# A change to a kernel

A Trainium2 kernel in raw Bass. Each change is traced through the code before it is run; then its result is given, and at the end why.

## The inputs

From the reference program:

~~~python
kernel_name = 'mk_gnn_preln_d4_gnn_r32_91e867'
~~~

The reference program's inputs, by name, type and shape:

~~~text
x: float32 [3125, 96]
src: int32 [100000]
dst: int32 [100000]
edge_attr_32: float32 [100000, 32]
edge_attr_96: float32 [100000, 96]
L1_gnn_W1: float32 [96, 96]
L1_gnn_b1: float32 [96]
L1_gnn_W2: float32 [96, 96]
L1_gnn_b2: float32 [96]
L1_gnn_W3: float32 [96, 96]
L1_gnn_b3: float32 [96]
L2_gnn_W1: float32 [96, 96]
L2_gnn_b1: float32 [96]
L2_gnn_W2: float32 [96, 96]
L2_gnn_b2: float32 [96]
L3_gnn_mW1: float32 [128, 96]
L3_gnn_mb1: float32 [96]
L3_gnn_mW2: float32 [96, 96]
L3_gnn_mb2: float32 [96]
L3_gnn_gW1: float32 [128, 96]
L3_gnn_gb1: float32 [96]
L3_gnn_gW2: float32 [96, 1]
L3_gnn_gb2: float32 [1]
L3_gnn_uW1: float32 [192, 96]
L3_gnn_ub1: float32 [96]
L3_gnn_uW2: float32 [96, 96]
L3_gnn_ub2: float32 [96]
L3_gnn_ln_g: float32 [96]
L3_gnn_ln_b: float32 [96]
~~~

## The kernel

This version passes the check below. Parts that the changes do not touch are left out, as marked.

~~~python
import concourse.bass as bass
from concourse import mybir
from contextlib import ExitStack
N = 3125
D = 96
DE = 32
E = 100000
NP = 125
NT = N // NP
EP = 128
GT = 8
NG = 98
ET = NG * GT
SUB = 4
NPAIR = ET // 2
CW = N + 3
BANK = 512
# ... lines 18 to 25 left out
SPAN = 64
# ... lines 27 to 31 left out
STEPS = 8191
WIN = 20
NW = -(-N // WIN)
WB = 4
WG = 12
# ... lines 37 to 53 left out
class Chain:
    def __init__(self, engine, sem):
        self.engine, self.sem, self.count = engine, sem, 0
    def __call__(self, instruction):
        self.count += 1
        instruction.then_inc(self.sem, 1)
        self.engine.wait_ge(self.sem, self.count)
# ... lines 61 to 82 left out
class Memory:
    def __init__(self, nc, ctx, stage):
        self.nc, self.ctx, self.stage = nc, ctx, stage
    def sb(self, name, shape, dt):
        return self.ctx.enter_context(self.nc.sbuf_tensor(f"{self.stage}_{name}", shape, dt))
    def ps(self, name, shape, dt):
        return self.ctx.enter_context(self.nc.psum_tensor(f"{self.stage}_{name}", shape, dt))
    def sem(self, name):
        return self.ctx.enter_context(self.nc.semaphore(f"{self.stage}_{name}"))
def count_edges(nc, g, x, src, dst, dst_groups):
    with ExitStack() as ctx:
# ... lines 94 to 97 left out
        iota = work[:, 5 * BANK:5 * BANK + WIN * NT]
# ... lines 99 to 118 left out
        before = low[:, 2600:2728]
# ... lines 120 to 134 left out
        loaded = m.sem("loaded"); made = m.sem("made"); chain = m.sem("chain")
# ... lines 136 to 144 left out
        def slot_parts(of, at):
            slot = within(nc, of.snap(at), BANK)
            return slot, [hot[i][:, bass.ds(slot, WIN * NT)] for i in range(2)], near[:, bass.ds(slot, 256)]
        def windows(of, i, n=WG, lows=False):
            row = wins[0:1, bass.ds(i * WROW, n + 1 + n if lows else n + 1)]
            _, got = nc.values_load_multi_w_load_instructions(
                row, engines=[of], min_val=0, max_val=NW * NPAIR,
                skip_runtime_bounds_check_because="the table is made on the chip from the numbers of pairs")
            return [v & PAIRS for v in got[0:n + 1]], got[n + 1:]
        @block.sync
        def _(sp):
# ... lines 156 to 160 left out
        def _(pool):
            nc.gpsimd.iota(first, [[WIN, NW]], base=0, channel_multiplier=0,
                           allow_small_or_imprecise_dtypes=True).then_inc(made, 1)
            nc.gpsimd.iota(last, [[WIN, NW]], base=WIN - 1, channel_multiplier=0,
                           allow_small_or_imprecise_dtypes=True).then_inc(made, 1)
            nc.gpsimd.iota(tile_no, [[1, GT]], base=0, channel_multiplier=GT,
                           allow_small_or_imprecise_dtypes=True).then_inc(made, 1)
# ... lines 168 to 171 left out
            nc.gpsimd.memset(zeros, 0.0).then_inc(made, 1)
            pool.wait_ge(placed, 4)
            nc.gpsimd.affine_select(out=ident[:, :], in_=ident[:, :], compare_op=ALU.not_equal, fill=1.0,
                                    base=0, pattern=[[-1, 128]], channel_multiplier=1).then_inc(made, 1)
            nc.gpsimd.affine_select(out=before, in_=before, compare_op=ALU.is_gt, fill=0.0,
                                    base=0, pattern=[[1, 128]], channel_multiplier=-1).then_inc(made, 1)
            nc.gpsimd.affine_select(out=starts, in_=starts, compare_op=ALU.is_gt, fill=0.0,
                                    base=0, pattern=[[1, NW + 1]], channel_multiplier=-1).then_inc(made, 1)
            nc.gpsimd.affine_select(out=starts_far, in_=starts_far, compare_op=ALU.is_gt, fill=0.0,
                                    base=-128, pattern=[[1, NW + 1]], channel_multiplier=-1).then_inc(made, 1)
            nc.gpsimd.iota(start_at[:, :], [[-WIN * NT, NW + 2]], base=0, channel_multiplier=0,
                           allow_small_or_imprecise_dtypes=True).then_inc(made, 1)
            nc.gpsimd.iota(iota, [[1, WIN * NT]], base=0, channel_multiplier=0,
                           allow_small_or_imprecise_dtypes=True).then_inc(made, 1)
            nc.gpsimd.iota(pairs2, [[1, 128], [0, 2]], base=0, channel_multiplier=0,
                           allow_small_or_imprecise_dtypes=True).then_inc(made, 1)
        @block.scalar
        def _(act):
# ... lines 190 to 192 left out
            def empty(w, b, wide, end, j=None):
                act.wait_ge(used, end + 2)
# ... lines 195 to 197 left out
                got = sums[0:NP, b, 0:WIN * NT].rearrange("p (t h) -> p h t", h=NT)[:, :, 0:wide]
                nc.scalar.activation(to, got, ACT.Copy).then_inc(emptied[b], 1)
# ... lines 200 to 202 left out
            with act.Fori(0, NW // WG) as i:
                bounds, _ = windows(mybir.EngineType.Activation, i)
                for j in range(WG):
                    empty(i * WG + j, j % WB, WIN, bounds[j + 1], j)
            bounds, _ = windows(mybir.EngineType.Activation, NW // WG, NW % WG)
            for j in range(NW % WG):
                w = NW - NW % WG + j
                empty(w, j % WB, min(WIN, N - w * WIN), bounds[j + 1])
# ... lines 211 to 213 left out
        def _(dve):
            link = Chain(dve, chain)
            dve.wait_ge(loaded, 64)
            dve.wait_ge(made, 11)
# ... lines 218 to 238 left out
            link(nc.vector.tensor_scalar(strides, strides, 1.0 / SPAN, 0.5 / SPAN - 0.5, ALU.mult, ALU.add))
# ... lines 240 to 269 left out
            got = wins_ps[0:1, 0:NW + 1]
            low_of = wins_ps[0:1, 160:160 + NW]
            for k in range(WG + 1):
                nc.vector.tensor_copy(table[:, 0:whole, k:k + 1],
                                      got[:, k:k + 1 + WG * (whole - 1)][:, ::WG].unsqueeze(2))
            nc.vector.tensor_copy(table[:, 0:whole, WG + 1:2 * WG + 1],
                                  low_of[:, 0:WG * whole].rearrange("a (w k) -> a w k", k=WG))
            nc.vector.tensor_copy(table[:, whole, 0:left + 1], got[:, WG * whole:NW + 1])
            link(nc.vector.tensor_copy(table[:, whole, left + 1:2 * left + 1], low_of[:, WG * whole:NW]))
            steps = g["steps"][:, :].rearrange("a (n k) -> a n k", k=4)
            bounds = steps_ps[0:1, 0:NG + 1].unsqueeze(2)
            nc.vector.tensor_copy(steps[:, :, 0:1], bounds[:, 0:NG, :])
            nc.vector.tensor_copy(steps[:, :, 1:2], bounds[:, 1:NG + 1, :])
            link(nc.vector.tensor_copy(steps[:, :, 2:3], steps_ps[0:1, 128:128 + NG].unsqueeze(2)))
            nc.vector.memset(g["counts"][:, :].rearrange("p (t w) -> p t w", w=CW)[:, :, N:CW], 0.0).then_inc(tables, 1)
# ... lines 285 to 288 left out
            def compare(w, j, begin, end, lo):
                nth = dve.snap(w + 1)
                dve.reg_mov(tile, lo)
                dve.reg_mov(upto, end)
                dve.wait_ge(shifted, nth)
                dve.sem_inc(begun, 1)
                with dve.Fori(begin, upto):
# ... lines 296 to 301 left out
                    nc.vector.tensor_scalar(hots[0], iota, codes[:, 0:ET][:, bass.ds(now, 1)], None,
# ... lines 303 to 307 left out
                    nc.vector.tensor_scalar(hots[1], iota, code, None, ALU.is_equal).then_inc(ready[1], 1)
            with dve.Fori(0, NW // WG) as i:
                bounds, lows = windows(mybir.EngineType.DVE, i, lows=True)
                for j in range(WG):
                    compare(i * WG + j, j, bounds[j], bounds[j + 1], lows[j])
            bounds, lows = windows(mybir.EngineType.DVE, NW // WG, NW % WG, lows=True)
# ... lines 314 to 321 left out
        def _(pe):
# ... lines 323 to 325 left out
            pe.wait_ge(made, 11)
            pe.wait_ge(parts, 1)
            for a, (w0, n) in enumerate(part_w):
                nc.tensor.transpose(wins_ps[0:n, 256 * a:256 * a + NG], lo_part[:, w0:w0 + n], ident[0:NG, 0:NG])
                end = nc.tensor.transpose(wins_ps[0:n, 256 * a + 128:256 * a + 128 + NG], hi_part[:, w0:w0 + n],
                                          ident[0:NG, 0:NG])
            end.then_inc(turned, 1)
# ... lines 333 to 346 left out
            def gather(nth, b, begin, end):
                pe.reg_mov(upto, end)
# ... lines 349 to 351 left out
                with pe.Fori(begin, upto):
# ... lines 353 to 361 left out
            with pe.Fori(0, NW // WG) as i:
                bounds, _ = windows(mybir.EngineType.PE, i)
                for j in range(WG):
                    gather(i * (WG // WB) + (j // WB + 1), j % WB, bounds[j], bounds[j + 1])
            bounds, _ = windows(mybir.EngineType.PE, NW // WG, NW % WG)
# ... lines 367 to 370 left out
            for m0 in range(NT):
                for k in range(NT):
                    at = k * CW + m0 * NP
                    end = nc.tensor.matmul(table_ps[:, m0:m0 + 1], g["counts"][0:NP, at:at + 128], ones[:, :],
                                           start=(k == 0), stop=(k == NT - 1))
            end.then_inc(degrees, 1)
def power_iterations(nc, g):
    with ExitStack() as ctx:
# ... lines 379 to 397 left out
        def _(act):
# ... lines 399 to 416 left out
        def _(dve):
# ... lines 418 to 478 left out
        def _(pe):
# ... lines 480 to 502 left out
def transpose_counts(nc, g, stage):
    with ExitStack() as ctx:
# ... lines 505 to 509 left out
        full = m.sem("full"); near_out = m.sem("near_out"); far_out = m.sem("far_out"); made = m.sem("made")
# ... lines 511 to 514 left out
        def _(dve):
            nc.vector.tensor_copy(ident[:, :], g["ident"][0:NP, 0:NP]).then_inc(made, 1)
            for c, (a, b, n) in enumerate(chunks):
                dve.wait_ge(full, c + 1)
                got = near[0:NP, c % 4, 0:512].rearrange("p (n w) -> p n w", w=128)[:, 0:n, 0:NP]
                if a is None:
                    for i in range(n):
                        last = nc.vector.tensor_copy(counts[:, b + i, (b + i) * NP:(b + i + 1) * NP], got[:, i, :])
                else:
                    last = nc.vector.tensor_copy(counts[:, b:b + n, a * NP:(a + 1) * NP], got)
                last.then_inc(near_out, 1)
        @block.scalar
        def _(act):
            for c, (a, b, n) in enumerate(chunks):
                if a is not None:
                    act.wait_ge(full, c + 1)
                    got = far[0:NP, c % 4, 0:512].rearrange("p (n w) -> p n w", w=128)[:, 0:n, 0:NP]
                    to = counts[:, a, b * NP:(b + n) * NP].rearrange("p (n w) -> p n w", w=NP)
                    nc.scalar.activation(to, got, ACT.Copy).then_inc(far_out, 1)
        @block.tensor
        def _(pe):
            pe.wait_ge(made, 1)
# ... lines 537 to 553 left out
def convolutions(nc, g, weights, biases):
    with ExitStack() as ctx:
# ... lines 556 to 572 left out
        def _(sp):
# ... lines 574 to 581 left out
        def _(act):
# ... lines 583 to 603 left out
        def _(dve):
# ... lines 605 to 608 left out
            for c in range(3):
                for q, (m0, n) in enumerate(GROUPS):
                    k = c * ngr + q
                    dve.wait_ge(mixed, k + 1)
                    got = sums[0:NP, 2 + q % 2, 0:n * 128].rearrange("p (n w) -> p n w", w=128)[:, :, 0:D]
                    nc.vector.tensor_tensor(t[:, m0:m0 + n, :], got, spread(dinv[:, m0:m0 + n], D),
# ... lines 615 to 641 left out
        def _(pe):
            for c in range(3):
# ... lines 644 to 658 left out
                    if c:
                        pe.wait_ge(passed, (c - 1) * ngr + q + 1)
                    if q >= 2:
                        pe.wait_ge(turned_out, k - 1)
                    for i in range(n):
                        last = nc.tensor.transpose(sums[0:D, q % 2, i * 128:i * 128 + NP], h[:, m0 + i, :],
                                                   g["ident"][0:NP, 0:NP])
                    last.then_inc(turned, 1)
                    if q >= 1:
                        mix(q - 1)
                mix(ngr - 1)
                for q, (m0, n) in enumerate(GROUPS):
                    k = c * ngr + q
                    if q >= 2:
                        pe.wait_ge(drained, k - 1)
                    if q == 0:
                        pe.wait_ge(value, (c + 1) * ngr)
                    for i in range(n):
                        for j in range(NT):
                            if q == 0 and i == 0 and j % 4 == 0:
                                pe.wait_ge(split, c * ngr + j // 4 + 1)
                            at = j * CW + (m0 + i) * NP
                            last = nc.tensor.matmul(sums[:, 4 * (q % 2) + i, 0:3 * D], counts[0:NP, at:at + 128],
                                                    parts[:, j, :], start=(j == 0), stop=(j == NT - 1))
                    last.then_inc(summed, 1)
def group_steps(nc, g, of, group):
    _, (begin, end, base) = nc.values_load_multi_w_load_instructions(
        g["steps"][0:1, group * 4:group * 4 + 3], engines=[of], min_val=0, max_val=NG * (N // SPAN + 1),
        skip_runtime_bounds_check_because="the table is made on the chip from node numbers up to N")
    return begin & STEPS, end & STEPS, base
def picked_tiles(group):
    first = group // 2 * WIDE
    return [(first, GT - 1)] if group % 2 == 0 else [(first + 1, GT - 2), (first + 2, GT - 1)]
class GateInputs:
    def __init__(self, nc, ctx, weights):
        m = Memory(nc, ctx, "pre")
        mw1, mb1, mw2, mb2, gw1, gb1, gw2, gb2, uw1, ub1, uw2, ub2, ln_g, ln_b = weights
        self.mw1, self.gw1 = mw1, gw1
        self.iota = m.sb("iota", [EP, N + SPAN], F32)
        self.dst_f = m.sb("dst_f", [EP, ET], F32)
        self.aggT = m.sb("aggT", [D + 1, N + SPAN], F32)
        self.hT = m.sb("hT", [D, N], F32)
        self.first = m.sb("first", [NP, 2, 4, 2 * D], F32)
        self.wh = m.sb("wh", [D, 2 * D], F32)
        self.we = m.sb("we", [4 * DE, 4 * 2 * D], F32)
        self.b1 = m.sb("b1", [NP, 2 * D], F32)
        self.gw2 = m.sb("gw2", [EP, D], F32)
        self.gb2 = m.sb("gb2", [EP, 1], F32)
        self.mw2 = m.sb("mw2", [D + 1, D], F32)
        self.uh = m.sb("uh", [D, D], F32)
        self.ua = m.sb("ua", [D, D], F32)
        self.ub1 = m.sb("ub1", [D, 1], F32)
        self.uw2 = m.sb("uw2", [D, D], F32)
        self.ub2 = m.sb("ub2", [NP, D], F32)
        self.scale = m.sb("scale", [NP, D], F32)
        self.shift = m.sb("shift", [NP, D], F32)
        self.loaded = m.sem("loaded"); self.we_cleared = m.sem("we_cleared"); self.agg_cleared = m.sem("agg_cleared")
        self.first_out = m.sem("first_out"); self.first_stored = [m.sem(f"first_stored{i}") for i in range(2)]
        self.table = nc.dram_tensor("first_rows", [N, 2 * D], F32, kind="Internal").ap()
        row = lambda v, n: v.unsqueeze(0).to_broadcast([n, v.shape[0]])
        self.loads = [(self.wh[:, 0:D], mw1[0:D, :]), (self.wh[:, D:2 * D], gw1[0:D, :]),
                      (self.b1[:, 0:D], row(mb1, NP)), (self.b1[:, D:2 * D], row(gb1, NP)),
                      (self.gw2[:, :], row(gw2.rearrange("d a -> (d a)"), EP)), (self.gb2[:, :], row(gb2, EP)),
                      (self.mw2[0:D, :], mw2), (self.mw2[D:D + 1, :], row(mb2, 1)),
                      (self.uh[:, :], uw1[0:D, :]), (self.ua[:, :], uw1[D:2 * D, :]),
                      (self.ub1[:, :], ub1.unsqueeze(1)), (self.uw2[:, :], uw2), (self.ub2[:, :], row(ub2, NP)),
                      (self.scale[:, :], row(ln_g, NP)), (self.shift[:, :], row(ln_b, NP))]
def message_layer(nc, g, src_rows, dst, edges, w1, b1, w2, b2, pre):
    with ExitStack() as ctx:
# ... lines 728 to 731 left out
        dst_f, iota, hT, first = pre.dst_f, pre.iota, pre.hT, pre.first
        rows = m.sb("rows", [EP, RING, GT, D], F32)
        edge = m.sb("edge", [EP, RING, GT, D], F32)
        onehot = m.sb("onehot", [EP, LAG, GT, SPAN], F32)
# ... lines 736 to 739 left out
        aggT = m.sb("aggT", [D, N + SPAN], F32)
# ... lines 741 to 747 left out
        total = [sums[0:D, b, 0:SPAN] for b in range(LAG)]
        got_rows = [sums[:, 2 + i, 0:3 * D] for i in range(WIDE)]
        wide = [sums[0:NP, b, 0:WIDE * EP] for b in (6, 7)]
        loaded = m.sem("loaded"); made = m.sem("made"); chain = m.sem("chain")
# ... lines 752 to 766 left out
        def _(sp):
# ... lines 768 to 781 left out
                if group >= RING:
                    sp.wait_ge(added, group - RING + 1)
                sp.dma_start(edge[:, r, :, :].rearrange("p k d -> p (k d)"),
                             edges[group, :, :]).then_inc(edge_ready[r], 16)
                c = group // 2 + 2
                if group % 2 == 0 and c < NG // 2:
                    load_row(c)
                if group == RING - 1:
                    for to, frm in pre.loads:
                        sp.dma_start(to, frm).then_inc(pre.loaded, 16)
                    sp.wait_ge(pre.we_cleared, 1)
                    for k in range(4):
                        at = 2 * D * k
                        sp.dma_start(pre.we[DE * k:DE * (k + 1), at:at + D],
                                     pre.mw1[D:D + DE, :]).then_inc(pre.loaded, 16)
                        sp.dma_start(pre.we[DE * k:DE * (k + 1), at + D:at + 2 * D],
                                     pre.gw1[D:D + DE, :]).then_inc(pre.loaded, 16)
            tiles = pre.table.rearrange("(t p) d -> p t d", p=NP)
            for q, (m0, n) in enumerate(GROUPS):
                sp.wait_ge(pre.first_out, q + 1)
                sp.dma_start(tiles[:, m0:m0 + n, :], first[:, q % 2, 0:n, :]).then_inc(pre.first_stored[q % 2], 16)
        @block.gpsimd
        def _(pool):
            nc.gpsimd.iota(node_no[:, :], [[NP, NT]], base=0, channel_multiplier=1,
                           allow_small_or_imprecise_dtypes=True).then_inc(numbered, 1)
            nc.gpsimd.iota(iota[:, :], [[1, N + SPAN]], base=0, channel_multiplier=0,
                           allow_small_or_imprecise_dtypes=True).then_inc(made, 1)
            nc.gpsimd.memset(aggT[:, N:N + SPAN], 0.0).then_inc(made, 1)
            pool.wait_ge(g["h_stored"], 16 * len(GROUPS))
            for group in range(NG):
                r = group % RING
                if group >= RING:
                    pool.wait_ge(rows_free, group - RING + 1)
                for k in range(GT - len(picked_tiles(group))):
                    at = group * GT + k
                    nc.gpsimd.indirect_dma_start(
                        out=rows[:, r, k, :], out_offset=None, in_=table,
                        in_offset=bass.IndirectOffsetOnAxis(ap=src_i[:, at:at + 1], axis=0),
                    ).then_inc(rows_ready[r], 16)
            nc.gpsimd.memset(pre.aggT[:, :], 0.0).then_inc(pre.agg_cleared, 1)
        @block.scalar
        def _(act):
            def widen(c):
                act.wait_ge(row_loaded[c % 2], 16 * (c // 2 + 1))
                if c >= 2:
                    act.wait_ge(picked, WIDE * (c - 1))
                nc.scalar.activation(wide[c % 2], src_row[:, c % 2, :], ACT.Copy).then_inc(widened, 1)
            nc.scalar.activation(parts[:, :, 0:D], h[:, :, :], ACT.Copy).then_inc(rounded, 1)
            widen(0)
            act.wait_ge(rest, 1)
            nc.scalar.activation(parts[:, :, D:2 * D], t[:, :, :], ACT.Copy).then_inc(rounded, 1)
            for q, (m0, n) in enumerate(GROUPS):
                act.wait_ge(turned, q + 1)
                nc.scalar.activation(aggT[:, m0 * NP:(m0 + n) * NP].rearrange("p (n w) -> p n w", w=NP),
                                     sums[0:D, 4 + q % 2, 0:n * 128].rearrange("p (n w) -> p n w", w=128)[:, :, 0:NP],
                                     ACT.Copy).then_inc(turned_out, 1)
            act.wait_ge(turned_out, len(GROUPS))
            widen(1)
            for group in range(NG):
                r = group % RING
                act.wait_ge(added, group + 1)
                nc.scalar.activation(rows[:, r, :, :], rows[:, r, :, :], ACT.Relu).then_inc(sent, 1)
                c = group // 2 + 2
                if group % 2 == 1 and c < NG // 2:
# ... lines 846 to 850 left out
                if q >= 2:
                    act.wait_ge(mixed, q - 1)
                nc.scalar.activation(hid[:, q % 2, 0:n * NP], sums[0:D, 2 + q % 2, 0:n * NP], ACT.Relu,
                                     bias=b1_sb[:, 0:1]).then_inc(hidden_out, 1)
            def turn_out(q):
                m0, n = GROUPS[q]
                act.wait_ge(hT_ready, q + 1)
                nc.scalar.activation(hT[:, m0 * NP:(m0 + n) * NP].rearrange("p (n w) -> p n w", w=NP),
                                     sums[0:D, 6 + q % 2, 0:n * 128].rearrange("p (n w) -> p n w", w=128)[:, :, 0:NP],
                                     ACT.Copy).then_inc(hT_out, 1)
            def root(q):
                m0, n = GROUPS[q]
                act.wait_ge(root_asked, q + 1)
                nc.scalar.activation(s[:, 2, m0:m0 + n], s[:, 1, m0:m0 + n], ACT.Sqrt).then_inc(root_done, 1)
            last_q = len(GROUPS)
            hide(0)
            for turn in range(last_q + 2):
                if turn + 1 < last_q:
                    hide(turn + 1)
                if turn >= 2:
                    turn_out(turn - 2)
                if turn < last_q:
                    root(turn)
        @block.vector
        def _(dve):
            link = Chain(dve, chain)
            nc.vector.memset(pre.we[:, :], 0.0).then_inc(pre.we_cleared, 1)
            def make_picks(group):
                c = group // 2
                dve.wait_ge(widened, c + 1)
                for i, k in picked_tiles(group):
                    if i >= WIDE:
                        dve.wait_ge(gathered, i - WIDE + 1)
                    at = i % WIDE * EP
                    source = wide[c % 2][:, at:at + EP].unsqueeze(1).to_broadcast([NP, NT, EP])
                    nc.vector.tensor_tensor(pick[:, i % WIDE, :, :], source, spread(node_no[:, :], EP),
                                            ALU.is_equal).then_inc(picked, 1)
            def take_rows(group):
                for i, k in picked_tiles(group):
                    dve.wait_ge(gathered, i + 1)
                    nc.vector.reduce_sum(rows[:, group % RING, k, :],
                                         got_rows[i % WIDE].rearrange("p (a d) -> p d a", d=D), AX
                                         ).then_inc(placed, 1)
            dve.wait_ge(rounded, 1)
            nc.vector.tensor_tensor(t[:, :, :], h[:, :, :], parts[:, :, 0:D], ALU.subtract).then_inc(rest, 1)
            dve.wait_ge(numbered, 1)
            make_picks(0)
            dve.wait_ge(rounded, 2)
            nc.vector.tensor_tensor(parts[:, :, 2 * D:3 * D], t[:, :, :], parts[:, :, D:2 * D],
                                    ALU.subtract).then_inc(split, 1)
            make_picks(1)
            dve.wait_ge(loaded, 80)
            dve.wait_ge(made, 2)
            link(nc.vector.tensor_copy(dst_f[:, :], dst_i[:, :]))
            dve.wait_ge(turned_out, len(GROUPS))
            def add_edges(group):
                turn, r = divmod(group, RING)
                dve.wait_ge(edge_ready[r], 16 * (turn + 1))
                by_dma = sum(GT - len(picked_tiles(i)) for i in range(r, group + 1, RING))
                dve.wait_ge(rows_ready[r], 16 * by_dma)
                dve.wait_ge(placed, picked_tiles(group)[-1][0] + 1)
                nc.vector.tensor_tensor(rows[:, r, :, :], rows[:, r, :, :], edge[:, r, :, :],
                                        ALU.add).then_inc(added, 1)
            def add_total(slot, nth):
                to = aggT[:, bass.ds(within(nc, dve.snap(stretch[slot]), N), SPAN)]
                upto = dve.snap(due[slot])
                dve.wait_ge(step_added, nth)
                dve.wait_ge(step_summed, upto)
                nc.vector.tensor_tensor(to, to, total[slot], ALU.add).then_inc(step_added, 1)
            def make_onehots(group):
                slot = group % LAG
                begin, end, base = group_steps(nc, g, mybir.EngineType.DVE, group)
                with dve.Fori(begin, end) as step:
                    add_total(slot, step + 1)
                    at = within(nc, base + (step - begin) * SPAN, N)
                    dve.reg_mov(stretch[slot], at)
                    dve.reg_mov(due[slot], step + 2)
                    nodes = iota[:, bass.ds(at, SPAN)].unsqueeze(1).to_broadcast([EP, GT, SPAN])
                    targets = dst_f[:, group * GT:(group + 1) * GT].unsqueeze(2).to_broadcast([EP, GT, SPAN])
                    nc.vector.tensor_tensor(onehot[:, slot, :, :], nodes, targets,
                                            ALU.is_equal).then_inc(onehot_ready, 1)
                if group >= LAG:
                    dve.sem_inc(rows_free, 1)
                return end
            stretch = [dve.alloc_register(f"msg_stretch{i}") for i in range(LAG)]
            due = [dve.alloc_register(f"msg_due{i}") for i in range(LAG)]
            for slot in range(LAG):
                dve.reg_mov(stretch[slot], N)
                dve.reg_mov(due[slot], 1)
                link(nc.vector.memset(total[slot], 0.0))
            for group in range(NG):
                take_rows(group)
                add_edges(group)
                steps = make_onehots(group)
                if group + 2 < NG:
                    make_picks(group + 2)
            for i in range(LAG):
                add_total((NG + i) % LAG, steps + (1 + i))
            dve.wait_ge(step_added, steps + (1 + LAG))
            dve.sem_inc(all_summed, 1)
            def norm_rows(q):
# ... lines 952 to 954 left out
                got = sums[0:NP, 4 + q % 2, 0:n * 128].rearrange("p (n w) -> p n w", w=128)[:, :, 0:D]
                nc.vector.tensor_tensor(v, got, b2_sb[:, :].unsqueeze(1).to_broadcast([NP, n, D]),
                                        ALU.add).then_inc(mixed_out, 1)
                dve.wait_ge(mixed_out, q + 1)
                link(nc.vector.scalar_tensor_tensor(out=v, in0=v, scalar=0.0, in1=h[:, m0:m0 + n, :],
                                                    op0=ALU.max, op1=ALU.add))
                link(nc.vector.tensor_tensor(to, to, v, ALU.add))
                normalize_relu(nc, link, root_asked, root_done, dve, to, h[:, m0:m0 + n, :], v,
                               s[:, :, m0:m0 + n], q + 1)
                dve.sem_inc(normed, 1)
            def bias_first(q):
                m0, n = GROUPS[q]
                dve.wait_ge(first_ready, q + 1)
                if q >= 2:
                    dve.wait_ge(pre.first_stored[q % 2], 16 * (q // 2))
                got = sums[0:NP, 0:2, :].rearrange("p b (a d) -> p (b a) d", d=256)
                nc.vector.tensor_tensor(first[:, q % 2, 0:n, :], got[:, 0:n, 0:2 * D],
                                        pre.b1[:, :].unsqueeze(1).to_broadcast([NP, n, 2 * D]),
                                        ALU.add).then_inc(pre.first_out, 1)
            dve.wait_ge(pre.loaded, 16 * (len(pre.loads) + 8))
            for turn in range(len(GROUPS) + 3):
                if turn < len(GROUPS):
                    norm_rows(turn)
                if turn >= 3:
                    bias_first(turn - 3)
        @block.tensor
        def _(pe):
            pe.sem_inc(step_summed, 1)
            pe.sem_inc(step_added, 1)
            for q, (m0, n) in enumerate(GROUPS):
                if q >= 2:
                    pe.wait_ge(turned_out, q - 1)
                for i in range(n):
                    last = nc.tensor.transpose(sums[0:D, 4 + q % 2, i * 128:i * 128 + NP], h[:, m0 + i, :],
                                               g["ident"][0:NP, 0:NP])
                last.then_inc(turned, 1)
            def gather_rows(group):
                for i, k in picked_tiles(group):
                    pe.wait_ge(picked, i + 1)
                    if i >= WIDE:
                        pe.wait_ge(placed, i - WIDE + 1)
                    for j in range(NT):
                        last = nc.tensor.matmul(got_rows[i % WIDE], pick[:, i % WIDE, j, :], parts[:, j, :],
                                                start=(j == 0), stop=(j == NT - 1))
                    last.then_inc(gathered, 1)
            pe.wait_ge(turned_out, len(GROUPS))
            pe.wait_ge(split, 1)
            gather_rows(0)
            gather_rows(1)
            for group in range(NG):
                begin, end, _ = group_steps(nc, g, mybir.EngineType.PE, group)
                pe.wait_ge(sent, group + 1)
                with pe.Fori(begin, end) as step:
                    pe.wait_ge(step_added, step + 2)
                    pe.wait_ge(onehot_ready, step + 1)
                    for k in range(GT):
                        last = nc.tensor.matmul(total[group % LAG], rows[:, group % RING, k, :],
                                                onehot[:, group % LAG, k, :],
                                                start=(k == 0), stop=(k == GT - 1))
                    last.then_inc(step_summed, 1)
                if group + 2 < NG:
                    gather_rows(group + 2)
            pe.wait_ge(all_summed, 1)
            pe.wait_ge(pre.loaded, 16 * (len(pre.loads) + 8))
            def hide(q):
                m0, n = GROUPS[q]
                if q >= 2:
                    pe.wait_ge(hidden_out, q - 1)
                nc.tensor.matmul(sums[0:D, 2 + q % 2, 0:n * NP], w1_sb[:, :], aggT[:, m0 * NP:(m0 + n) * NP],
                                 start=True, stop=True).then_inc(hidden, 1)
            def mix(q):
                pe.wait_ge(hidden_out, q + 1)
                if q >= 2:
                    pe.wait_ge(mixed_out, q - 1)
                for i in range(GROUPS[q][1]):
                    last = nc.tensor.matmul(sums[0:NP, 4 + q % 2, i * 128:i * 128 + D],
# ... lines 1031 to 1062 left out
def gated_layer(nc, g, pre, edges_T, out):
    with ExitStack() as ctx:
# ... lines 1065 to 1067 left out
        dst_f, iota, aggT, hT, we, loaded = pre.dst_f, pre.iota, pre.aggT, pre.hT, pre.we, pre.loaded
# ... lines 1069 to 1072 left out
        onehot = m.sb("onehot", [EP, LAG, GT, SPAN], F32)
# ... lines 1074 to 1082 left out
        total = [sums[0:D + 1, b, 0:SPAN] for b in (6, 7)]
        stored = m.sem("stored"); made = m.sem("made"); chain = m.sem("chain")
# ... lines 1085 to 1097 left out
        def _(sp):
# ... lines 1099 to 1111 left out
        def _(pool):
            nc.gpsimd.memset(passed[:, :, :, D:D + 1], 1.0).then_inc(made, 1)
# ... lines 1114 to 1131 left out
        def _(act):
# ... lines 1133 to 1139 left out
                if group >= 2:
                    act.wait_ge(gate_sum, group - 1)
                nc.scalar.activation(gated[:, group % 2, :, :], r[:, :, D:2 * D], ACT.Gelu).then_inc(gate_in, 1)
                if group >= KEPT:
                    act.wait_ge(group_done, group - KEPT + LAG + 1)
                nc.scalar.activation(passed[:, group % KEPT, :, 0:D], r[:, :, 0:D], ACT.Gelu).then_inc(rows_used, 1)
            def open_gates(group):
                act.wait_ge(gate_sum, group + 1)
                nc.scalar.activation(gate[:, group % 3, :], gate[:, group % 3, :], ACT.Tanh, scale=0.5,
                                     bias=gb2_sb[:, 0:1]).then_inc(gate_out, 1)
            for turn in range(NG + 1):
                if turn < NG:
                    activate(turn)
                if turn:
                    open_gates(turn - 1)
            for q, (m0, n) in enumerate(GROUPS):
                act.wait_ge(hidden, q + 1)
                if q >= 2:
                    act.wait_ge(mixed, q - 1)
                nc.scalar.activation(hid[:, q % 2, 0:n * NP], sums[0:D, q % 2, 0:n * NP], ACT.Gelu,
                                     bias=ub1_sb[:, 0:1]).then_inc(hidden_out, 1)
            act.wait_ge(root_asked, 1)
            nc.scalar.activation(s[:, 2, :], s[:, 1, :], ACT.Sqrt).then_inc(root_done, 1)
        @block.vector
        def _(dve):
            link = Chain(dve, chain)
            dve.wait_ge(loaded, 16 * LOADS)
            dve.wait_ge(made, 1)
            dve.wait_ge(pre.agg_cleared, 1)
            link(nc.vector.tensor_scalar(gb2_sb[:, :], gb2_sb[:, :], 0.5, None, ALU.mult))
            def add_edges(group):
                turn, r = divmod(group, RING)
                dve.wait_ge(rows_ready[r], 16 * GT * (turn + 1))
                dve.wait_ge(edge_mixed, group + 1)
                to = rows[:, r, :, :].rearrange("p k d -> p (k d)")
                b = 3 * (group % 2)
                products = sums[:, b:b + 3, :].rearrange("p b w -> p (b w)")
                nc.vector.tensor_tensor(to, to, products, ALU.add).then_inc(added, 1)
            def sum_gates(group):
                values = gated[:, group % 2, :, :]
                dve.wait_ge(gate_in, group + 1)
                nc.vector.tensor_tensor(values, values, gw2_sb[:, :].unsqueeze(1).to_broadcast([EP, GT, D]),
                                        ALU.mult).then_inc(weighed, 1)
                dve.wait_ge(weighed, group + 1)
                nc.vector.reduce_sum(gate[:, group % 3, :], values, AX).then_inc(gate_sum, 1)
            def add_total(slot, nth):
                to = aggT[:, bass.ds(within(nc, dve.snap(stretch[slot]), N), SPAN)]
                upto = dve.snap(due[slot])
                dve.wait_ge(step_added, nth)
                dve.wait_ge(step_summed, upto)
                nc.vector.scalar_tensor_tensor(out=to, in0=total[slot], scalar=0.5, in1=to,
                                               op0=ALU.mult, op1=ALU.add).then_inc(step_added, 1)
            def make_onehots(group):
                slot = group % LAG
                dve.wait_ge(gate_out, group + 1)
                begin, end, base = group_steps(nc, g, mybir.EngineType.DVE, group)
                with dve.Fori(begin, end) as step:
                    add_total(slot, step + 1)
                    at = within(nc, base + (step - begin) * SPAN, N)
                    dve.reg_mov(stretch[slot], at)
                    dve.reg_mov(due[slot], step + 2)
                    nodes = iota[:, bass.ds(at, SPAN)].unsqueeze(1).to_broadcast([EP, GT, SPAN])
                    targets = dst_f[:, group * GT:(group + 1) * GT].unsqueeze(2).to_broadcast([EP, GT, SPAN])
                    open_by = gate[:, group % 3, :].unsqueeze(2).to_broadcast([EP, GT, SPAN])
                    hot = onehot[:, slot, :, :]
                    nc.vector.tensor_tensor(hot, nodes, targets, ALU.is_equal).then_inc(onehot_made, 1)
                    dve.wait_ge(onehot_made, step + 1)
                    nc.vector.scalar_tensor_tensor(out=hot, in0=open_by, scalar=1.0, in1=hot,
                                                   op0=ALU.add, op1=ALU.mult).then_inc(onehot_ready, 1)
                dve.sem_inc(group_done, 1)
                return end
            stretch = [dve.alloc_register(f"stretch{i}") for i in range(LAG)]
            due = [dve.alloc_register(f"due{i}") for i in range(LAG)]
            dve.wait_ge(joined_out, 2)
            for slot in range(LAG):
                dve.reg_mov(stretch[slot], N)
                dve.reg_mov(due[slot], 1)
                link(nc.vector.memset(total[slot], 0.0))
            for turn in range(NG + 2):
                if turn < NG:
                    add_edges(turn)
                if 0 < turn <= NG:
                    sum_gates(turn - 1)
                if turn > 1:
                    steps = make_onehots(turn - 2)
            for i in range(LAG):
                add_total((NG + i) % LAG, steps + (1 + i))
            dve.wait_ge(step_added, steps + (1 + LAG))
            dve.sem_inc(all_summed, 1)
            dve.wait_ge(biased, 2)
            square = rows[0:NP, 0:2, :, :].rearrange("p r k d -> p (r k d)")[:, 0:NT * D].rearrange(
                "p (t d) -> p t d", d=D)
            total_of, var, root, inv, tmp = (s[:, i, :] for i in range(5))
            for q, (m0, n) in enumerate(GROUPS):
                v, d, sq = (a[:, m0:m0 + n, :] for a in (t, h, square))
                dve.wait_ge(mixed, q + 1)
                got = sums[0:NP, 2 + q % 2, 0:n * 128].rearrange("p (n w) -> p n w", w=128)[:, :, 0:D]
                nc.vector.tensor_tensor(v, got, v, ALU.add).then_inc(mixed_out, 1)
                dve.wait_ge(mixed_out, q + 1)
                link(nc.vector.reduce_sum(total_of[:, m0:m0 + n], v, AX))
                link(nc.vector.scalar_tensor_tensor(out=d, in0=spread(total_of[:, m0:m0 + n], D), scalar=-1.0 / D,
                                                    in1=v, op0=ALU.mult, op1=ALU.add))
                link(nc.vector.tensor_tensor(sq, d, d, ALU.mult))
                link(nc.vector.reduce_sum(var[:, m0:m0 + n], sq, AX))
            link(nc.vector.tensor_scalar(var, var, 1.0 / D, EPS, ALU.mult, ALU.add))
            inverse_root(nc, link, root_asked, root_done, dve, var, root, inv, tmp, 1)
            for m0, m1 in CHUNKS:
                d, wide = h[:, m0:m1, :], [NP, m1 - m0, D]
                link(nc.vector.tensor_tensor(d, d, spread(inv[:, m0:m1], D), ALU.mult))
                link(nc.vector.tensor_tensor(d, d, scale_sb[:, :].unsqueeze(1).to_broadcast(wide), ALU.mult))
                nc.vector.tensor_tensor(x[:, m0:m1, :], x[:, m0:m1, :], d, ALU.add).then_inc(written, 1)
        @block.tensor
        def _(pe):
            pe.sem_inc(step_summed, 1)
            pe.sem_inc(step_added, 1)
            pe.wait_ge(loaded, 16 * LOADS)
            nc.tensor.transpose(sums[0:D, 6, 0:D + 1], mw2_sb[:, :], g["ident"][0:D + 1, 0:D + 1]).then_inc(joined, 1)
            pe.wait_ge(joined_out, 1)
            nc.tensor.matmul(sums[0:D + 1, 7, 0:D], mw2T[:, :], ua[:, :], start=True, stop=True).then_inc(joined, 1)
            def mix_edges(group):
                pe.wait_ge(edge_ready[group % SLOTS], 16 * (group // SLOTS + 1))
                if group >= 2:
                    pe.wait_ge(added, group - 1)
                b, wide, split = 3 * (group % 2), 4 * 2 * D, BANK // 2
                for half, bank, to, frm, end in ((0, b, 0, 0, BANK), (0, b + 1, 0, BANK, wide),
                                                 (1, b + 1, split, 0, split), (1, b + 2, 0, split, wide)):
                    last = nc.tensor.matmul(sums[:, bank, to:to + end - frm], edge[:, group % SLOTS, half, :],
                                            we[:, frm:end], start=True, stop=True)
                last.then_inc(edge_mixed, 1)
            def sum_messages(group):
                begin, end, _ = group_steps(nc, g, mybir.EngineType.PE, group)
                pe.wait_ge(rows_used, group + 1)
                with pe.Fori(begin, end) as step:
                    pe.wait_ge(step_added, step + 2)
                    pe.wait_ge(onehot_ready, step + 1)
                    for k in range(GT):
                        last = nc.tensor.matmul(total[group % LAG], passed[:, group % KEPT, k, :],
                                                onehot[:, group % LAG, k, :],
                                                start=(k == 0), stop=(k == GT - 1))
                    last.then_inc(step_summed, 1)
            mix_edges(0)
            for turn in range(NG + 2):
                if turn + 1 < NG:
                    mix_edges(turn + 1)
                if turn > 1:
                    sum_messages(turn - 2)
            pe.wait_ge(all_summed, 1)
            pe.wait_ge(joined_out, 2)
            def hide(q):
                m0, n = GROUPS[q]
                if q >= 2:
                    pe.wait_ge(hidden_out, q - 1)
                nodes = slice(m0 * NP, (m0 + n) * NP)
                nc.tensor.matmul(sums[0:D, q % 2, 0:n * NP], uh[:, :], hT[:, nodes], start=True, stop=False)
                nc.tensor.matmul(sums[0:D, q % 2, 0:n * NP], joint[:, :], aggT[:, nodes],
# ... lines 1295 to 1306 left out
def build(nc, x, src, src_rows, dst, dst_groups, weights, biases, edges_96, edges_32, l2, l3, out, probe=None):
    with ExitStack() as ctx:
# ... lines 1309 to 1314 left out
        g["steps"] = m.sb("steps", [1, NG * 4], I32)
        g["src_i"] = m.sb("src_i", [EP, ET], I32)
        g["h_rows"] = nc.dram_tensor("h_rows", [N, D], F32, kind="Internal").ap()
# ... lines 1318 to 1342 left out
def kernel(**inputs):
# ... lines 1344 to 1349 left out
    src, dst = padded(inputs["src"], 0), padded(inputs["dst"], N)
# ... lines 1351 to 1367 left out
    out = nc.dram_tensor("out", (N, D), F32, kind="ExternalOutput").ap()
# ... lines 1369 to 1372 left out
~~~

## The check

Each version is built for the chip and then run in the instruction-level simulator with its race detector on. The run must end, and the outputs must be finite and agree with the reference within bounds. A version can fail by a data race, a semaphore race, a deadlock, NaN or inf, wrong values, a read of memory that it has not written, or a refusal by the build. The simulator fills memory that was never written with NaN and refuses most reads of bytes that still belong to an earlier tile.

## Change 1, to the kernel above

~~~diff
--- before.py
+++ after.py
@@ -681,11 +681,18 @@
                             last = nc.tensor.matmul(sums[:, 4 * (q % 2) + i, 0:3 * D], counts[0:NP, at:at + 128],
                                                     parts[:, j, :], start=(j == 0), stop=(j == NT - 1))
                     last.then_inc(summed, 1)
-def group_steps(nc, g, of, group):
-    _, (begin, end, base) = nc.values_load_multi_w_load_instructions(
-        g["steps"][0:1, group * 4:group * 4 + 3], engines=[of], min_val=0, max_val=NG * (N // SPAN + 1),
+def pair_steps(nc, g, of, group):
+    _, got = nc.values_load_multi_w_load_instructions(
+        g["steps"][0:1, group * 4:group * 4 + 7], engines=[of], min_val=0, max_val=NG * (N // SPAN + 1),
         skip_runtime_bounds_check_because="the table is made on the chip from node numbers up to N")
-    return begin & STEPS, end & STEPS, base
+    return [(got[4 * i] & STEPS, got[4 * i + 1] & STEPS, got[4 * i + 2]) for i in range(2)]
+class GroupSteps:
+    def __init__(self, nc, g, of):
+        self.nc, self.g, self.of = nc, g, of
+    def __call__(self, group):
+        if group % 2 == 0:
+            self.pair = pair_steps(self.nc, self.g, self.of, group)
+        return self.pair[group % 2]
 def picked_tiles(group):
     first = group // 2 * WIDE
     return [(first, GT - 1)] if group % 2 == 0 else [(first + 1, GT - 2), (first + 2, GT - 1)]
@@ -873,6 +880,7 @@
                     root(turn)
         @block.vector
         def _(dve):
+            steps_of = GroupSteps(nc, g, mybir.EngineType.DVE)
             link = Chain(dve, chain)
             nc.vector.memset(pre.we[:, :], 0.0).then_inc(pre.we_cleared, 1)
             def make_picks(group):
@@ -919,7 +927,7 @@
                 nc.vector.tensor_tensor(to, to, total[slot], ALU.add).then_inc(step_added, 1)
             def make_onehots(group):
                 slot = group % LAG
-                begin, end, base = group_steps(nc, g, mybir.EngineType.DVE, group)
+                begin, end, base = steps_of(group)
                 with dve.Fori(begin, end) as step:
                     add_total(slot, step + 1)
                     at = within(nc, base + (step - begin) * SPAN, N)
@@ -979,6 +987,7 @@
                     bias_first(turn - 3)
         @block.tensor
         def _(pe):
+            steps_of = GroupSteps(nc, g, mybir.EngineType.PE)
             pe.sem_inc(step_summed, 1)
             pe.sem_inc(step_added, 1)
             for q, (m0, n) in enumerate(GROUPS):
@@ -1002,7 +1011,7 @@
             gather_rows(0)
             gather_rows(1)
             for group in range(NG):
-                begin, end, _ = group_steps(nc, g, mybir.EngineType.PE, group)
+                begin, end, _ = steps_of(group)
                 pe.wait_ge(sent, group + 1)
                 with pe.Fori(begin, end) as step:
                     pe.wait_ge(step_added, step + 2)
@@ -1162,6 +1171,7 @@
             nc.scalar.activation(s[:, 2, :], s[:, 1, :], ACT.Sqrt).then_inc(root_done, 1)
         @block.vector
         def _(dve):
+            steps_of = GroupSteps(nc, g, mybir.EngineType.DVE)
             link = Chain(dve, chain)
             dve.wait_ge(loaded, 16 * LOADS)
             dve.wait_ge(made, 1)
@@ -1192,7 +1202,7 @@
             def make_onehots(group):
                 slot = group % LAG
                 dve.wait_ge(gate_out, group + 1)
-                begin, end, base = group_steps(nc, g, mybir.EngineType.DVE, group)
+                begin, end, base = steps_of(group)
                 with dve.Fori(begin, end) as step:
                     add_total(slot, step + 1)
                     at = within(nc, base + (step - begin) * SPAN, N)
@@ -1250,6 +1260,7 @@
                 nc.vector.tensor_tensor(x[:, m0:m1, :], x[:, m0:m1, :], d, ALU.add).then_inc(written, 1)
         @block.tensor
         def _(pe):
+            steps_of = GroupSteps(nc, g, mybir.EngineType.PE)
             pe.sem_inc(step_summed, 1)
             pe.sem_inc(step_added, 1)
             pe.wait_ge(loaded, 16 * LOADS)
@@ -1267,7 +1278,7 @@
                                             we[:, frm:end], start=True, stop=True)
                 last.then_inc(edge_mixed, 1)
             def sum_messages(group):
-                begin, end, _ = group_steps(nc, g, mybir.EngineType.PE, group)
+                begin, end, _ = steps_of(group)
                 pe.wait_ge(rows_used, group + 1)
                 with pe.Fori(begin, end) as step:
                     pe.wait_ge(step_added, step + 2)
~~~

### Trace

1. The diff, hunk by hunk.
- `group_steps` becomes `pair_steps`: the slice of `g["steps"]` grows from 3 int32 columns to 7, and two triples come back.
- `GroupSteps` is new: it loads on even groups, keeps `self.pair`, and returns the member `group % 2`.
- Message layer, vector and tensor blocks: one `steps_of` each, replacing the call in `make_onehots` and in the group loop.
- Gated layer, vector and tensor blocks: one `steps_of` each, replacing the calls in `make_onehots` and `sum_messages`.
- No semaphore, PSUM bank, slot or shape of a compute operand changes.

2. Does the slice stay inside the tensor? The table is `m.sb("steps", [1, NG * 4], I32)`, which is 392 columns. Group 0 reads columns 0..6, group 48 reads 192..198, and group 96 reads 384..390. NG is 98, so the last even group is 96 and no load starts at 97. The largest end is 391, below 392. No access leaves the row, and all of it is on partition 0.

3. Do the indices pick the right entries? `got[4 * i], got[4 * i + 1], got[4 * i + 2]` for i=0 are columns 4g, 4g+1, 4g+2, the old triple of group g. For i=1 they are got[4], got[5], got[6], which are columns 4(g+1), 4(g+1)+1, 4(g+1)+2, the old triple of group g+1. For group 49 the load was made at 48: columns 192+4..192+6 are 196..198, and 49*4 is 196. For group 97 they are 388, 389, 390, and 97*4 is 388. The values are identical.

4. Who writes those columns? The writers are:
- `steps[:, :, 0:1]` from `bounds[:, 0:NG, :]`
- `steps[:, :, 1:2]` from `bounds[:, 1:NG + 1, :]`
- `steps[:, :, 2:3]` from `steps_ps[0:1, 128:128 + NG]`, under `link`

The view is `(n k)` with k=4, so all 98 triples are written. Column 3 of each group has no printed writer. The new slice covers it: got[3] is column 4g+3 (3 at group 0, 195 at 48, 387 at 96). The old slice `group * 4:group * 4 + 3` never touched it.

5. What does that extra word do? The word goes into an integer register. `pair_steps` uses positions 0,1,2 and 4,5,6 only, and got[3] enters no mask, loop bound, address or wait. No ALU result or output can depend on it. The call keeps `skip_runtime_bounds_check_because`, so the source requests no runtime comparison of that word with `max_val`. The simulator's fill would put a NaN pattern there, an int32 word that no float instruction consumes. Two things remain open: whether an omitted line clears the table, and whether a register load of an unwritten word is itself refused. The Trainium skill does not say. This is a real exposure to G, without any path to wrong numbers.

6. Is the table stable between the load and the later use? The printed writes to `g["steps"]` are all in `count_edges`. The message and gated layers only read it. Loading group 1's triple at group 0 therefore returns the same values as loading it later. A read on DVE beside a read on PE of the same SBUF bytes is no race. Ordering of the table's writes before the layers rests on stage boundaries outside the diff; the first load is still group 0, at the same program point on each engine, so it starts no earlier. The earliest load of an odd triple also comes after that first load.

7. Are the calls in even-then-odd order on every engine? Message DVE: `for group in range(NG)` calls `make_onehots(group)` with 0,1,...,97. Message PE: `for group in range(NG)` calls `steps_of(group)` the same way. Gated DVE: `if turn > 1: steps = make_onehots(turn - 2)` with turns 2..99 gives 0..97. Gated PE: `sum_messages(turn - 2)` gives 0..97. Each block builds its own object, named with its own engine, so no DVE register is handed to PE. The first call is even in all four, so `self.pair` exists before group 1.

8. Does a register survive the loop between the two uses? The odd triple is loaded outside any `Fori`, before the even group's loop, and is used after it. Inside that loop the code rewrites only `stretch[slot]`, `due[slot]` and the loop's own counter. `stretch` and `due` are separately allocated by `alloc_register`. No `reg_mov` targets a `got` entry or `self.pair`. The load also executes unconditionally, so the loop cannot skip it.

9. Could the register count be too high? One load now asks for 7 values instead of 3, with an odd triple live across one loop. The passing code in `windows` asks DVE for n+1+n = 25 values with WG=12, and PE for 13. In the message layer DVE additionally keeps LAG pairs of `stretch` and `due`; the number of values live at once is about 6 plus these and loop temporaries. That is below the 25 that already coexist with `tile` and `upto` in `compare`. A load width of 7 is also between widths already used.

10. Do the semaphore targets still agree? Start with steps 0..k of group 0: DVE waits `step_added >= step + 1`, PE waits `step_added >= step + 2` and `onehot_ready >= step + 1`. Both engines take begin and end from the same words, so iteration counts match. With begin=0 and end=2 as sample bounds, PE adds 2 to `step_summed` after its initial 1, and `due[slot]` is step+2, giving 2 then 3. At group 97 `end` is got[5] & 8191, and `steps` returned from it feeds `add_total(..., steps + (1 + i))` and `step_added >= steps + (1 + LAG)`. That is the same end value as before, so the tail waits are met as before.

11. Does fewer loads remove an ordering that something needed? `pe.wait_ge(sent, group + 1)`, `pe.wait_ge(rows_used, group + 1)` and `dve.wait_ge(gate_out, group + 1)` all remain in place for odd groups. `rows_free` and `group_done` increments are unchanged. The one-hot and total buffers are protected by `step_added`, `step_summed` and `onehot_ready`, not by the load. Dropping 49 loads per engine per layer leaves every data wait standing.

12. Weighing. Indices, lifetimes, call order and waits hold. The riskiest new access is column 4g+3, read without a printed writer; its effect is closed by `got[4 * i]`, `got[4 * i + 1]`, `got[4 * i + 2]`, which never select position 3. If it fails, G on that word comes first, at the message layer's group 0. The forecast is a pass, with that reservation.

Verdict before the run: it passes the check (chance of passing: 60 in 100).

### Result

The version read memory that it had not written, or went out of bounds.

~~~text
RuntimeError: Attempt to read data for sbuf tensor all_steps (id: 10) accessed memory that's partially uninitialized
~~~

## Trying a fix

Step 5's open question is answered: the message's `all_steps` is likely `g["steps"]`, and `partially uninitialized` fits column 4g+3 inside the 7-column slice of `pair_steps`. A repair can write that column in `count_edges`, before the existing `link`, keeping one load per pair.

~~~diff
--- before.py
+++ after.py
@@ -281,4 +281,5 @@
             nc.vector.tensor_copy(steps[:, :, 0:1], bounds[:, 0:NG, :])
             nc.vector.tensor_copy(steps[:, :, 1:2], bounds[:, 1:NG + 1, :])
+            nc.vector.tensor_copy(steps[:, :, 3:4], bounds[:, 0:NG, :])
             link(nc.vector.tensor_copy(steps[:, :, 2:3], steps_ps[0:1, 128:128 + NG].unsqueeze(2)))
             nc.vector.memset(g["counts"][:, :].rearrange("p (t w) -> p t w", w=CW)[:, :, N:CW], 0.0).then_inc(tables, 1)
~~~

The added copy fills all 98 fourth columns with the values of column 0, so every word of each 7-column load is written. It has the operand form of its neighbours and stands before the same `link`, so semaphore counts stay. No tensor grows. The remaining risk is that seven values per load, with the older pair still held, exhaust an engine's registers; the build already passed, which makes that unlikely. A pass is expected. Chance of passing: 88 in 100.

The patched version passed the check.

The run confirms that writing the fourth column of the table removes the refused read, and that the paired load then passes; it was not run on a chip. The patch removes the unwritten read that the check refuses: each word of a pair's load now has a writer, and the change stays whole. No bound, address or wait uses the word that it fills, so the kernel computes the same as without it, and the patch only quiets the check. It adds one small copy in `count_edges`. That `all_steps` is `g["steps"]` was read from its name, and the pass bears it out.

## Why change 1 failed

The rule that decides the case comes from the check: a version fails by "a read of memory that it has not written". It looks at the bytes that are read, whether or not their value is used later.

Before the change, the slice `group * 4:group * 4 + 3` protected these lines: it stopped after the three written words of each group and left the padding word alone.

On a chip the word would do no harm in itself: `got[3]` enters no bound, address or wait, and the call skips the runtime bounds check. That was not run.

The trace in hindsight. Step 4 found the word, "got[3] is column 4g+3", and step 5 then left open whether a load of an unwritten word is refused. The check's own text settles it. Step 5 argued instead from the unused value and from NaN, which bears on wrong numbers and not on a read. Step 12 repeated this when it called the effect "closed" by the entries selected afterwards, and so ranked the refusal below a pass. The three printed slice writes and the 7-column read made a failure the likelier forecast, though a left-out line could still have cleared the table.

Step 9's claim about live values rests on a partial count, since loop temporaries were not counted; the patched version, which keeps the 7-value load, shows that the registers suffice.

Step 6 was right that the table is stable, yet stability says nothing about words never filled. Its last sentence is wrong: the triple of group 1 comes from the same call as that of group 0, not from a later load. Steps 2, 3 and 7 hold.

To carry over. When a change widens a read, as by merging the loads of several records into one, list every word in the new range, including any padding between records, and find a writer for each; discarding the loaded value does not excuse the read under this check.
